# A change to a kernel

A Trainium2 kernel in raw Bass. Each change is traced through the code before it is run; then its result is given, and at the end why.

## The inputs

From the reference program:

~~~python
kernel_name = 'mk_xattn_ffn_d2_seqx_r4_6bf1f6'
~~~

The reference program's inputs, by name, type and shape:

~~~text
x: float32 [16, 128, 512]
ctx_2048: float32 [16, 128, 512]
L0_xattn_Wi: float32 [1536, 16]
L0_xattn_bi: float32 [16]
L0_xattn_Wf: float32 [1536, 16]
L0_xattn_bf: float32 [16]
L0_xattn_ln_scale: float32 [512]
L0_ffn_rms_weight: float32 [512]
L0_ffn_router_w: float32 [512, 8]
L0_ffn_w_gate: float32 [8, 512, 256]
L0_ffn_w_up: float32 [8, 512, 256]
L0_ffn_w_down: float32 [8, 256, 512]
L0_ffn_sw_gate: float32 [512, 256]
L0_ffn_sw_up: float32 [512, 256]
L0_ffn_sw_down: float32 [256, 512]
L1_xattn_q_w: float32 [512, 2048]
L1_xattn_q_b: float32 [2048]
L1_xattn_k_w: float32 [512, 2048]
L1_xattn_k_b: float32 [2048]
L1_xattn_v_w: float32 [512, 2048]
L1_xattn_v_b: float32 [2048]
L1_xattn_ki_w: float32 [512, 2048]
L1_xattn_ki_b: float32 [2048]
L1_xattn_vi_w: float32 [512, 2048]
L1_xattn_vi_b: float32 [2048]
L1_xattn_o_w: float32 [2048, 512]
L1_xattn_o_b: float32 [512]
L1_xattn_nq_s: float32 [2048]
L1_xattn_nkt_s: float32 [2048]
L1_xattn_nki_s: float32 [2048]
L1_ffn_weight: float32 [512, 512]
L1_ffn_bias: float32 [512]
~~~

## The kernel

This version passes the check below. Parts that the changes do not touch are left out, as marked.

~~~python
from contextlib import ExitStack
import numpy as np
import concourse.bass as bass
from concourse import mybir
F32 = mybir.dt.float32
F32R = mybir.dt.float32r
BF16 = mybir.dt.bfloat16
U32 = mybir.dt.uint32
ALU = mybir.AluOpType
ACT = mybir.ActivationFunctionType
AX = mybir.AxisListType.X
P = 128
B, S, D = 16, 128, 512
T = B * S
C = D // P
GB = 4
G = B // GB
N = GB * S
H0, DH0 = 16, 32
E, F = 8, 256
FC = F // P
TILES = 2 * T // P + E - 1
H1, DH1 = 16, 128
INNER = H1 * DH1
# ... lines 25 to 34 stand in the diff
LAST_LATE = []
LATE_BANKS = [2, 3, 0, 1]
class Own:
    def __init__(self, eng, sem):
        self.eng, self.sem, self.base, self.done, self.i, self.per = eng, sem, 0, 0, 0, 0
    def enter(self, i, per):
        self.base, self.done, self.i, self.per = self.base + self.done, 0, i, per
    def leave(self, trips):
        assert self.done == self.per, (self.done, self.per)
        self.base, self.done, self.i, self.per = self.base + trips * self.per, 0, 0, 0
    def __call__(self, ins):
        ins.then_inc(self.sem, 1)
        self.done += 1
        self.eng.wait_ge(self.sem, self.i * self.per + (self.base + self.done))
class Phase:
# ... lines 50 to 64 left out
    def sb(self, name, shape, dt=F32):
        return self.stack.enter_context(self.nc.sbuf_tensor(f"{self.name}_{name}", shape, dt))
    def sem(self, name):
        self.sems.append(self.nc.alloc_semaphore(name=f"{self.name}_{name}"))
        return self.sems[-1]
# ... lines 70 to 81 left out
        self.nc, self.K = nc, K
# ... lines 83 to 118 left out
def values_and_gates(nc, K, M, A, E1, x_split, lead, trail, a, v_dram, tail_dram, split_dram, xn_dram, ct_dram, g_dram):
    with Phase(nc, "values") as ph:
        sb, sem = ph.sb, ph.sem
        QUADS = H1 // 4
        FOURS = [(q, g) for q in range(QUADS) for g in range(G) if (q, g) not in DEFERRED + [TAIL] + LAST_LATE]
        OF = [(q, g * GB + b) for q, g in FOURS for b in range(GB)]
        UNITS = len(OF)
# ... lines 126 to 133 left out
        raw = A.gmax[:, 2:4, :].rearrange("p k n -> p (k n)").rearrange("p (c n) -> p c n", c=C)
# ... lines 135 to 143 left out
        bias = sb("bias", [64, 1])
# ... lines 145 to 160 left out
        product, even_done, odd_done = sem("product"), sem("even_done"), sem("odd_done")
# ... lines 162 to 166 left out
        fmin_done, fabs_done, exp_done, sp_done = sem("fmin_done"), sem("fabs_done"), sem("exp_done"), sem("sp_done")
# ... lines 168 to 172 left out
        ps = K.ps
# ... lines 174 to 176 left out
        def _(sp):
# ... lines 178 to 183 left out
            w_dram = a["L1_xattn_vi_w"]
# ... lines 185 to 460 left out
        def _(pe):
# ... lines 462 to 499 left out
            def gates_ctx(g):
                cols = slice(g * N, (g + 1) * N)
# ... lines 502 to 547 left out
        ins = three_passes(nc, ps[:, TAIL_BANKS[b], :], split[:, 1, 0, c, rows], split[:, 1, 1, c, rows], tail_w[:, 0, c],
                           tail_w[:, 1, c], c == 0, c == C - 1)
    return ins
def heads_and_keys(nc, K, M, A, E1, tail_dram, tail_w, tail_v, ctx_dram, ln_scale, xn_dram, ct_dram, g_dram, split_dram, w_dram, b_dram, k_dram, rk):
    PER = H0
    PAIRS = PER // 2
# ... lines 554 to 557 left out
    UNITS = PER * G
    with Phase(nc, "heads") as ph:
        sb, sem = ph.sb, ph.sem
# ... lines 561 to 570 left out
        raw = sb("raw", [P, 2, C, 2 * P])
# ... lines 572 to 576 left out
        total = sb("total", [P, T])
# ... lines 578 to 582 left out
        abs_done, mean_done, centred, sq_done, var_done, std_done, fac_done, norm_done, scale_done, res_done = (
            sem("abs_done"), sem("mean_done"), sem("centred"), sem("sq_done"), sem("var_done"), sem("std_done"),
            sem("fac_done"), sem("norm_done"), sem("scale_done"), sem("res_done"))
# ... lines 586 to 589 left out
        product, key_done, ksq_done, total_blank, total_done = (
            sem("product"), sem("key_done"), sem("ksq_done"), sem("total_blank"), sem("total_done"))
        sums, rk_done = sem("sums"), sem("rk_done")
# ... lines 593 to 620 left out
        EARLY = (G - 1) * GB
        block = ph.block()
        ps = K.ps
# ... lines 624 to 1086 left out
            def keys(g, m):
                u = unit_number(g, m)
                if m == 0:
                    pe.wait_ge(split_loaded, (g + 1) * 2 * C * 16)
                pe.wait_ge(wt_done, u + 1)
                if from_unit(g, m, 2):
                    pe.wait_ge(ksq_done, u - 1)
                part = lambda k, c: split[:, bass.ds(half(g), 1), k, c, :].rearrange("p a n -> p (a n)")
                for c in range(C):
                    ins = three_passes(nc, ps[:, 6 + m % 2, :], wl[:, m % 2, c, :], wt[:, m % 2, c, :], part(0, c),
                                       part(1, c), c == 0, c == C - 1)
                ins.then_inc(product, 1)
# ... lines 1099 to 1120 left out
def mlstm(nc, K, E1, x_split, a, tail_dram, tail_w, tail_v, v_dram, split_dram, ct_dram, k_dram, rk):
    xn_dram = nc.dram_tensor("xn_turned", [C, P, T], F32).ap()
    g_dram = nc.dram_tensor("running_max", [H0 * T], F32).ap()
    with Phase(nc, "mlstm") as ph:
        M, A = Gates(), Ahead()
        M.nat = ph.sb("nat", [P, 2, G, GB, H0])
        A.ctx, A.kT = ph.sb("ctx", [P, GB, D]), ph.sb("kT", [P, C, N])
        A.q, A.gmax = ph.sb("q", [P, 2, N]), ph.sb("gmax", [P, 4, 2 * N])
        A.out = E1.raw[:, 0:4 * GB * DH1].rearrange("p (k b d) -> p k b d", k=4, b=GB)
        A.v_stored = ph.sem("v_stored")
        A.loaded_ctx = ph.sem("loaded_ctx")
        A.g_ring = [ph.sem(f"g_ring{k}") for k in range(4)]
        A.q_ring = [ph.sem(f"q_ring{k}") for k in range(2)]
        A.kT_ring = [ph.sem(f"kT_ring{c}") for c in range(C)]
# ... lines 1135 to 1140 left out
    sb, sem = ph.sb, ph.sem
# ... lines 1142 to 1144 left out
    row = sb("row", [P, B])
# ... lines 1146 to 1150 left out
    before = sb("before", [P, P])
# ... lines 1152 to 1160 left out
    at = sb("at", [P, 2, B])
# ... lines 1162 to 1164 left out
    both_done, counted = sem("both_done"), sem("counted")
# ... lines 1166 to 1185 left out
        own = Own(dve, own_dve)
# ... lines 1187 to 1248 left out
    E1.raw, E1.raw_loaded = outer.sb("raw", [P, SHARED]), outer.sem("raw_loaded")
# ... lines 1250 to 1253 left out
    E1.scale, E1.rw = inner.sb("scale", [P, B]), inner.sb("rw", [P, C, E])
    E1.loaded, E1.small_loaded = inner.sem("loaded"), inner.sem("small_loaded")
# ... lines 1256 to 1258 left out
def turned_and_shared(nc, K, R, E1, tail_w, tail_v, v_dram, lead, trail, normal, logits, rows_dram, gate_up_dram, rk, rk_dram):
    UP, DOWN = C * F, 2 * C * F
    GU = C * 2 * F
    EARLY = (G - 1) * GB
    with Phase(nc, "shared") as ph:
        sb, sem = ph.sb, ph.sem
# ... lines 1265 to 1285 left out
        ps = K.ps
# ... lines 1287 to 1449 left out
        def _(pe):
# ... lines 1451 to 1477 left out
            def up(u):
                cols = slice(u * N, (u + 1) * N)
# ... lines 1480 to 1529 left out
def routed_experts(nc, K, R, E1, rows_dram, hid_dram, y_dram, weights, parked, parked_raw, ct_dram, v_w):
    GU, DN = C * 2 * F, FC * D
    HALF = GU // 2
# ... lines 1533 to 1536 left out
    with Phase(nc, "routed") as ph:
        sb, sem = ph.sb, ph.sem
# ... lines 1539 to 1544 left out
        raw = [E1.raw[:, 0:GU], sb("raw", [P, GU])[:]]
# ... lines 1546 to 1575 left out
        ps = K.ps
# ... lines 1577 to 1591 left out
        LAST = ((TILES - 1) // 4, (TILES - 1) % 4)
# ... lines 1593 to 1652 left out
        def _(pool):
            def cut_by_pool(to, src, n):
                cols = [slice(k * 512, (k + 1) * 512) for k in range(src.shape[-1] // 512)]
# ... lines 1656 to 1696 left out
        def _(act):
            nc.scalar.activation(K.scrap[:], K.ones[:, 0:1], ACT.Silu)
            def cut_piece(c):
                cols = slice(c * 2 * F, (c + 1) * 2 * F)
                nc.scalar.activation(w[:, 0, 0, cols], raw[0][:, cols], ACT.Copy).then_inc(lead_piece, 1)
            def cut_gate_up(e):
                act.wait_ge(raw_loaded[e % 2], (e // 2 + 1) * 32)
                for k in range(2):
                    cols = slice(k * HALF, (k + 1) * HALF)
                    nc.scalar.activation(w[:, e, 0, cols], raw[e % 2][:, cols], ACT.Copy).then_inc(lead_cut, 1)
            def lead_of(t):
# ... lines 1708 to 1712 left out
                for c in range(C):
                    ins = nc.scalar.activation(lead[:, par, c, :], ps[:, par, c * P:(c + 1) * P], ACT.Copy,
                                               scale=wcol[:, c:c + 1])
# ... lines 1716 to 1790 left out
        def _(dve):
            def cut_piece(c):
                cols = slice(c * 2 * F, (c + 1) * 2 * F)
# ... lines 1794 to 1796 left out
            def cut_gate_up(e):
                for k in range(2):
                    cols = slice(k * HALF, (k + 1) * HALF)
# ... lines 1800 to 1865 left out
        def _(pe):
# ... lines 1867 to 1931 left out
            for n in range(TILES):
                t = (n // 4, n % 4)
                down_product(t, expert_of(t))
                if n == 1:
                    turn_hidden(LAST)
            pe.wait_ge(parked_trail, 2 * C)
            for c in range(C):
                ins = three_passes(nc, ps[:, LATE_BANKS[0], :], parked[:, 0, 0, c, 0:S], parked[:, 0, 1, c, 0:S],
# ... lines 1940 to 1946 stand in the diff
    HEADS_RING = 3
    RING = 4
    with Phase(nc, "queries") as ph:
        sb, sem = ph.sb, ph.sem
# ... lines 1951 to 1961 left out
        raw = [sb("raw", [P, C, W2])[:], A.rkb[:].rearrange("p k n -> p (k n)").rearrange("p (c n) -> p c n", c=C)]
        wl = sb("wl", [P, EARLY, C, W2], F32R)
        bias = sb("bias", [P, H1])
        sq = sb("sq", [P, 2, N])
        total = sb("total", [P, T])
# ... lines 1967 to 1973 left out
        wl_done, wt_done, product, head_done, sq_done, total_done = (
            sem("wl_done"), sem("wt_done"), sem("product"), sem("head_done"), sem("sq_done"), sem("total_done"))
        q_stored = [sem(f"q_stored{k}") for k in range(HEADS_RING)]
        tern_loaded, abs_done, tern_sum, scaled, edged, low_done, tern_done, tern_turned, tern_copied, tern_stored = (
            sem("tern_loaded"), sem("abs_done"), sem("tern_sum"), sem("scaled"), sem("edged"), sem("low_done"),
            sem("tern_done"), sem("tern_turned"), sem("tern_copied"), sem("tern_stored"))
        small_loaded, wo_loaded, wo_lead, wo_trail, bias_done = (
# ... lines 1981 to 1986 stand in the diff
        LATE = [(i, b) for i in range(len(DEFERRED)) for b in range(GB)]
        BEFORE_TURN = 7
# ... lines 1989 to 1991 left out
        def trail(g, c):
            return rows_split[:, g, 1, c, :]
# ... lines 1994 to 1999 stand in the diff
        for g in range(G - 1):
            through = max(u for u, (h, of) in enumerate(UNITS) if of == g) + 1
            CUTS[through], CUTS[through + 1] = (4 * g, 4 * g + 1), (4 * g + 2, 4 * g + 3)
        LAST = [max(u for u, (h, g) in enumerate(UNITS) if h // 2 == p) for p in range(PAIRS)]
# ... lines 2004 to 2007 left out
        def _(sp):
# ... lines 2009 to 2030 left out
            for u, (h, g) in enumerate(UNITS):
# ... lines 2032 to 2037 left out
                if u == 24:
                    sp.wait_ge(late_stored, 16 * len(DEFERRED))
                    sp.dma_start(tern, tern_w.rearrange("(c p) i -> p c i", p=P)).then_inc(tern_loaded, 16)
# ... lines 2041 to 2044 left out
                if u == 44:
                    sp.wait_ge(tern_copied, C)
                    sp.dma_start(tern_dram, low.rearrange("p c d -> p (c d)")).then_inc(tern_stored, 16)
# ... lines 2048 to 2054 stand in the diff
                    for k in range(HEADS_RING):
                        sp.wait_ge(q_stored[k], 16 * len(range(k, 4, HEADS_RING)))
                    for j in range(4):
                        sp.dma_start(q_ahead[:, j, :], q_dram[j, :, 0:N]).then_inc(q_loaded, 16)
                sp.wait_ge(head_done, u + 1)
                sp.dma_start(q_dram[h, :, g * N:(g + 1) * N], head[:, u % HEADS_RING, :]).then_inc(q_stored[u % HEADS_RING], 16)
            sp.wait_ge(small_loaded, 16 * sum(late == 0 for *_, late in A.loads))
# ... lines 2062 to 2069 stand in the diff
                if b >= RING:
                    pool.wait_ge(acc_done, b - RING + 1)
                for j in range(2):
                    nc.gpsimd.indirect_dma_start(
                        out=y[:, b % RING, j, :], out_offset=None, in_=y_dram,
                        in_offset=bass.IndirectOffsetOnAxis(ap=R.slot[:, j, b:b + 1], axis=0)
                    ).then_inc(fetched[b % RING], 16)
            for p in range(EARLY, PAIRS):
                pool.wait_ge(raw_loaded[p % 2], 16 * (p // 2 + 1))
                pool.wait_ge(product, LAST[p - EARLY] + 1)
# ... lines 2080 to 2090 left out
        def _(act):
# ... lines 2092 to 2097 left out
            def root(g):
                act.wait_ge(aggregated, g + 1)
                nc.scalar.activation(K.rstd[:, g * GB:(g + 1) * GB], K.mv[:, g * GB:(g + 1) * GB, 1], ACT.Sqrt,
                                     bias=K.eps5[:, 0:1]).then_inc(rooted, 1)
# ... lines 2102 to 2126 left out
            for u, (h, g) in enumerate(UNITS):
# ... lines 2128 to 2140 left out
                for i in CUTS.get(u, ()):
                    act.wait_ge(wo_loaded, 16 * len(A.pieces))
                    nc.scalar.activation(wo[:, i, 0], A.raw[:, i], ACT.Copy).then_inc(wo_lead, 1)
                if u == 33:
                    act.wait_ge(tern_loaded, 16)
                    nc.scalar.activation(low, tern, ACT.Abs, accum_out=rows[:]).then_inc(abs_done, 1)
                if u in (40, 42):
# ... lines 2148 to 2156 stand in the diff
                for k in range(2):
                    dve.wait_ge(wl_done, 2 * p + k + 1)
                    nc.vector.tensor_tensor(wt[:, p % EARLY, 2 * k:2 * k + 2, :], raw[p % 2][:, 2 * k:2 * k + 2, :],
# ... lines 2160 to 2213 left out
            for u in range(len(UNITS)):
                g, k = divmod(u, FIRST_HEADS)
                ahead = g + 1 < G
# ... lines 2217 to 2219 left out
                if ahead and k == GB - 1:
                    normalise(g + 1)
                for t in TURNS.get(u, ()):
                    turn_trail(t)
                for i in CUTS.get(u, ()):
# ... lines 2225 to 2230 stand in the diff
                    dve.wait_ge(tern_sum, 1)
                    nc.vector.tensor_scalar(L.scale[:], ps[:, 6, 0:1], 1.0 / (D * D), None, ALU.mult).then_inc(scaled, 1)
                    dve.wait_ge(scaled, 1)
                    nc.vector.tensor_scalar(edge[:, 0:1], L.scale[:], 1e-10, 0.5, ALU.add, ALU.mult)
                    nc.vector.tensor_scalar(edge[:, 1:2], L.scale[:], 1e-10, -0.5, ALU.add, ALU.mult).then_inc(edged, 1)
                    dve.wait_ge(edged, 1)
                    nc.vector.tensor_scalar(low, tern, edge[:, 1:2], None, ALU.is_lt).then_inc(low_done, 1)
                if u == 37:
# ... lines 2239 to 2247 stand in the diff
            def turn(t):
                g, c = divmod(t, C)
# ... lines 2250 to 2271 left out
            def group_sums(g):
                pe.wait_ge(total_done, max(v for v, unit in enumerate(UNITS) if unit[1] == g) + 1)
                for b in range(g * GB, (g + 1) * GB):
                    ins = nc.tensor.matmul(ps[:, 6, b:b + 1], total[:, b * S:(b + 1) * S], K.ones[:, 0:1],
                                           start=True, stop=True)
                return ins
            for u, (h, g) in enumerate(UNITS):
# ... lines 2279 to 2290 left out
                ins.then_inc(product, 1)
                for t in TURNS.get(u, ()):
                    turn(t)
                if u == 34:
                    pe.wait_ge(abs_done, 1)
                    nc.tensor.matmul(ps[:, 6, 0:1], K.ones[:], rows[:], start=True, stop=True).then_inc(tern_sum, 1)
                if u in (39, 41):
# ... lines 2298 to 2300 left out
                    for c in ((0, 1) if u == 39 else (2, 3)):
                        for o in range(C):
                            ins = nc.tensor.transpose(ps[:, 6 + c % 2, o * P:(o + 1) * P], tern[:, o, c * P:(c + 1) * P],
# ... lines 2304 to 2311 stand in the diff
    A = Weights()
    A.raw = ph.sb("raw", [P, H1, D])
    A.kcol, A.qcol, A.vbias = (ph.sb(n, [P, H1]) for n in ("kcol", "qcol", "vbias"))
    A.obias = ph.sb("obias", [P, D])
    A.rkb = ph.sb("rkb", [P, 2, N])
    A.k, A.v = ph.sb("k", [P, 4, N]), ph.sb("v", [P, 4, GB, DH1])
    A.pieces = [(A.raw[:, 2 * k:2 * k + 2], o_w[2 * k * P:2 * (k + 1) * P, :].rearrange("(h p) d -> p h d", p=P))
                for k in range(H1 // 2)]
    A.loads = [(A.obias[:], o_b.partition_broadcast(P), False, 0),
               (A.rkb[:, 0, :], rk_dram[0:N].partition_broadcast(P), False, 3),
               (A.k[:], k_dram[0:4, :, 0:N].rearrange("h p t -> p h t"), False, 2),
# ... lines 2323 to 2355 stand in the diff
        prob_T, probT_done, mixed, ol_done, ot_done, final, acc_done = (
            sem("prob_T"), sem("probT_done"), sem("mixed"), sem("ol_done"), sem("ot_done"), sem("final"), sem("acc_done"))
        own_dve, row_done, held_sp, held_act = sem("own_dve"), sem("row_done"), sem("held_sp"), sem("held_act")
        def group(it):
            return it >> 2 if isinstance(it, int) else within(nc, it >> 2, G - 1)
# ... lines 2361 to 2372 left out
        def ahead(it, par, j, d, step):
            q, k = divmod(j + d, 4)
            if not isinstance(it, int) or 0 <= it + q < IT:
                step(it + q, (par + q) % 2, k)
# ... lines 2377 to 2380 left out
        tern_loaded, staged, rows_turned, lead_done, trail_done, product, y_done, stored = (
            sem("tern_loaded"), sem("staged"), sem("rows_turned"), sem("lead_done"), sem("trail_done"),
            sem("product"), sem("y_done"), sem("stored"))
        early, late = slice(0, EARLY), slice(EARLY, B)
        block = ph.block()
        ps = K.ps
        @block.sync
        def _(sp):
# ... lines 2389 to 2401 left out
            def load_rkb(g):
                sp.dma_start(rkb[:, bass.ds(half(g), 1), :].rearrange("p a n -> p (a n)"),
                             rk_dram[bass.ds(g * N, N)].partition_broadcast(P)).then_inc(rkb_loaded, 16)
            def loads(it):
                for j in range(4):
                    sp.wait_ge(kn_done, (it - 1) * 4 + j + 1)
# ... lines 2408 to 2410 left out
                    if not (isinstance(i, int) and i == 0):
                        sp.wait_ge(scores, (i - 1) * 4 + m + 1)
# ... lines 2413 to 2415 left out
                    if not (isinstance(i, int) and i == 0):
                        sp.wait_ge(mixed, (i - 1) * 4 + m + 1)
# ... lines 2418 to 2423 stand in the diff
                loads(g * QUADS)
                load_rkb(within(nc, (g + 1) & (G - 1), G - 1))
                for it in range(1, QUADS):
                    loads(g * QUADS + it)
            sp.wait_ge(scores, (IT - 2) * 4 + 4)
# ... lines 2429 to 2433 left out
            sp.dma_start(tern_bias[:], L.bias_dram.partition_broadcast(P)).then_inc(tern_bias_loaded, 16)
            sp.wait_ge(scores, IT * 4)
            sp.dma_start(ternT.rearrange("p c d -> p (c d)").bitcast(F32), tern_dram).then_inc(tern_loaded, 16)
# ... lines 2437 to 2441 left out
        def _(pool):
# ... lines 2443 to 2448 left out
            pool.wait_ge(wot_done, H1 - CUT)
            pool.sem_inc(wo_ready, 1 + IT - QUADS)
            pool.wait_ge(tern_bias_loaded, 16)
            for g in range(G - 1):
                for b in range(g * GB, (g + 1) * GB):
# ... lines 2454 to 2456 left out
                    nc.gpsimd.tensor_tensor(K.x[:, b, :], K.x[:, b, :], tern_bias[:], ALU.add).then_inc(tern_bias_done, 1)
            pool.wait_ge(staged, 1)
            for b in range(EARLY, B):
                pool.wait_ge(tern_bias_done, b)
# ... lines 2461 to 2468 stand in the diff
                act.wait_ge(max_done, n + 1)
                ph.hold(act, held_act)
                for b in range(GB):
                    ins = nc.scalar.activation(prob[:, j % 2, b, :], ps[:, j % 2, b * S:(b + 1) * S], ACT.Exp,
                                               bias=row[:, j % 2, 1, b:b + 1], scale=rq[:, bass.ds(g * GB + b, 1)],
                                               accum_out=row[:, j % 2, 2, b:b + 1])
                ins.then_inc(exp_done, 1)
            def turned(it, j):
                act.wait_ge(prob_T, it * 4 + j + 1)
                nc.scalar.activation(probT[:, j % 2, :], ps[:, 2 + j % 2, :], ACT.Copy).then_inc(probT_done, 1)
            def head(it, par, j):
                act.wait_ge(mixed, it * 4 + j + 1)
                ph.hold(act, held_act)
                nc.scalar.activation(ol[:, par, j, :], ps[:, 4 + j % 2, :], ACT.Identity,
                                     bias=vbias[:, bass.ds(quad_of(it) * 4 + j, 1)]).then_inc(ol_done, 1)
            def weight_lead(i):
# ... lines 2485 to 2496 stand in the diff
            head(IT - 1, 1, 3)
            act.wait_ge(shifted, 1)
            act.wait_ge(wo_ready, QUADS)
            for b in range(EARLY):
                nc.scalar.activation(L.normal[:, b, :], K.x[:, b, :], ACT.Identity, scale=K.rstd[:, b:b + 1],
                                     bias=L.shift[:, b:b + 1]).then_inc(normal_done, 1)
# ... lines 2503 to 2508 left out
            nc.scalar.activation(K.rstd[:, late], K.mv[:, late, 1], ACT.Sqrt, bias=K.eps5[:, 0:1]).then_inc(late_root, 1)
            for g in range(1, G):
                leads(g)
        @block.vector
# ... lines 2513 to 2520 stand in the diff
                if j == 0 and not (isinstance(it, int) and it < QUADS):
                    dve.wait_ge(rkb_loaded, group(it) * 16)
                nc.vector.scalar_tensor_tensor(kn[:, j % 2, :], k[:, j, :], kcol[:, bass.ds(quad_of(it) * 4 + j, 1)],
                                               rkb[:, bass.ds(half(group(it)), 1), :].rearrange("p a n -> p (a n)"), ALU.mult, ALU.mult).then_inc(kn_done, 1)
            def peak(it, j):
                n = it * 4 + j
                dve.wait_ge(scores, n + 1)
                r = row[:, j % 2]
                nc.vector.tensor_reduce(r[:, 0], ps[:, j % 2, :].rearrange("p (b s) -> p b s", b=GB), AX, ALU.max
                                        ).then_inc(row_done, 1)
                dve.wait_ge(row_done, n + 1)
                nc.vector.scalar_tensor_tensor(r[:, 1], r[:, 0], -1.0, rq[:, bass.ds(group(it) * GB, GB)], ALU.mult,
                                               ALU.mult).then_inc(max_done, 1)
            def divide(it, j):
                n = it * 4 + j
                dve.wait_ge(exp_done, FIRST + n + 1)
                r = row[:, j % 2]
                nc.vector.reciprocal(r[:, 3], r[:, 2]).then_inc(sum_done, 1)
                dve.wait_ge(sum_done, n + 1)
                nc.vector.tensor_tensor(prob[:, j % 2], prob[:, j % 2], r[:, 3].unsqueeze(2).broadcast_to([P, GB, S]),
                                        ALU.mult).then_inc(prob_done, 1)
            def rest(it, par, j):
                dve.wait_ge(ol_done, it * 4 + j + 1)
                nc.vector.scalar_tensor_tensor(ot[:, par, j, :], ps[:, 4 + j % 2, :], vbias[:, bass.ds(quad_of(it) * 4 + j, 1)],
                                               ol[:, par, j, :].bitcast(F32), ALU.add, ALU.subtract).then_inc(ot_done, 1)
            def add(it, b):
                dve.wait_ge(final, FIRST + it * GB + b + 1)
                dve.wait_ge(acc_done, FIRST + it * GB + b)
                xb = K.x[:, bass.ds(group(it) * GB + b, 1), :].rearrange("p a d -> p (a d)")
                nc.vector.tensor_tensor(xb, xb, ps[:, 6 + b % 2, :], ALU.add).then_inc(acc_done, 1)
            def body(it, par):
                for j in range(4):
                    ahead(it, par, j, -6, lambda i, p, k: add(i, k))
                    ahead(it, par, j, 3, lambda i, p, k: keys(i, k))
# ... lines 2555 to 2560 stand in the diff
                            for b in (2 * slot, 2 * slot + 1):
                                row_stats.batch(b)
                        if slot == 6:
                            dve.wait_ge(row_stats.summed, EARLY)
# ... lines 2565 to 2576 stand in the diff
            own(nc.vector.reciprocal(K.rstd[:, early], K.rstd[:, early]))
            nc.vector.scalar_tensor_tensor(L.shift[:], K.mv[:, early, 0], -1.0, K.rstd[:, early], ALU.mult, ALU.mult
                                           ).then_inc(shifted, 1)
# ... lines 2580 to 2586 left out
            def finish(g):
                for b in range(g * GB, (g + 1) * GB):
                    dve.wait_ge(product, b + 1)
# ... lines 2590 to 2603 left out
            nc.vector.reciprocal(K.rstd[:, late], K.rstd[:, late]).then_inc(late_inverted, 1)
# ... lines 2605 to 2610 left out
            for g in range(G):
                finish(g)
                if g + 2 < G:
# ... lines 2614 to 2621 stand in the diff
                if not (isinstance(it, int) and it == 0):
                    pe.wait_ge(q_ring[j], it * 16)
                pe.wait_ge(kn_done, it * 4 + j + 1)
                if n_before(it, j):
                    pe.wait_ge(exp_done, FIRST + it * 4 + j - 1)
                for b in range(GB):
                    s = slice(b * S, (b + 1) * S)
                    ins = nc.tensor.matmul(ps[:, j % 2, s], q[:, j, s], kn[:, j % 2, s], start=True, stop=True)
                ins.then_inc(scores, 1)
            def turn_prob(it, j):
                pe.wait_ge(prob_done, it * 4 + j + 1)
                if n_before(it, j):
                    pe.wait_ge(probT_done, FIRST + it * 4 + j - 1)
# ... lines 2635 to 2637 left out
            def mix(it, j):
                pe.wait_ge(probT_done, FIRST + it * 4 + j + 1)
                if not (isinstance(it, int) and it == 0):
                    pe.wait_ge(v_ring[j], it * 16)
                if n_before(it, j):
                    pe.wait_ge(ot_done, FIRST + it * 4 + j - 1)
                for b in range(GB):
                    s = slice(b * S, (b + 1) * S)
# ... lines 2646 to 2651 stand in the diff
                if not isinstance(it, int) or it * GB + b >= 2:
                    pe.wait_ge(acc_done, FIRST + it * GB + b - 1)
                rows = slice(b * S, (b + 1) * S)
                for j in range(4):
                    w = bass.ds(quad_of(it) * 4 + j, 1)
                    ins = three_passes(nc, ps[:, 6 + b % 2, :], ol[:, par, j, rows], ot[:, par, j, rows],
                                       wol[:, w, :].rearrange("p a d -> p (a d)"),
                                       wot[:, w, :].rearrange("p a d -> p (a d)"), j == 0, j == 3)
                ins.then_inc(final, 1)
            def body(it, par):
                for j in range(4):
                    ahead(it, par, j, 2, lambda i, p, k: score(i, k))
# ... lines 2664 to 2671 stand in the diff
            def turn_rows(g):
                if g == G - 1:
                    pe.wait_ge(staged, 1)
# ... lines 2675 to 2714 left out
def two_layers(nc, a, out):
    q_dram = nc.dram_tensor("q_heads", [H1, P, T], F32).ap()
    k_dram = nc.dram_tensor("k_heads", [H1, P, T], F32).ap()
    split_dram = nc.dram_tensor("ctx_split", [2, C, P, T], F32).ap()
    v_dram = nc.dram_tensor("v_heads", [H1, S, B, DH1], F32).ap()
    rows_dram = nc.dram_tensor("sorted_rows", [(TILES + 1) * P, D], F32).ap()
    y_dram = nc.dram_tensor("sorted_y", [TILES * P, D], F32).ap()
    hid_dram = nc.dram_tensor("sorted_hidden", [TILES, P, F], F32).ap()
    rk_dram = nc.dram_tensor("rk_rows", [T], F32).ap()
    tern_dram = nc.dram_tensor("tern_turned", [P, C * D], F32).ap()
    ct_dram = nc.dram_tensor("ctx_turned", [C, P, T], F32).ap()
    parked = nc.alloc_sbuf_tensor_at("parked", [P, 1 + len(DEFERRED), 2, C, N], F32R, offset=PARKED)
    parked_raw = nc.alloc_sbuf_tensor_at("parked_raw", [P, 1 + len(DEFERRED), 2, C, N], F32, offset=PARKED)
    tail_dram = nc.dram_tensor("value_split", [2, C, P, N], F32).ap()
    tail_w = nc.alloc_sbuf_tensor_at("tail_w", [P, 2, C, N], F32R, offset=TAIL_W)
    tail_v = nc.alloc_sbuf_tensor_at("tail_v", [P, 4, GB, DH1], F32, offset=TAIL_V)
# ... lines 2731 to 2736 stand in the diff
        K = Kept()
        K.x = kept("x_kept", [P, B, D])
        K.ident, K.ones = kept("ident", [P, P]), kept("ones", [P, P])
        K.eps5, K.eps6 = kept("eps5", [P, 1]), kept("eps6", [P, 1])
        K.scrap = kept("scrap", [P, 1])
        rq, rk = kept("rq", [P, B]), kept("rk", [P, B])
        K.ps = stack.enter_context(nc.psum_tensor("banks", [P, 8, 512], F32))
        R = Routing()
        R.weight = kept("weight", [P, 2, B])
        R.slot = stack.enter_context(nc.sbuf_tensor("slot", [P, 2, B], U32))
        R.expert = stack.enter_context(nc.sbuf_tensor("expert", [P, TILES + 1], U32))
        K.stats, K.mv, K.rstd = kept("stats", [P, B, 6]), kept("mv", [P, B, 2]), kept("rstd", [P, B])
        setup(nc, K)
        routed_weights = [a[f"L0_ffn_w_{n}"] for n in ("gate", "up", "down")]
        with Phase(nc, "of_ffn") as outer:
            with Phase(nc, "of_shared") as inner:
                E1 = first_ffn_operands(outer, inner, a)
                mlstm(nc, K, E1, x_split, a, tail_dram, tail_w, tail_v, v_dram, split_dram, ct_dram, k_dram, rk)
                with Phase(nc, "of_x1") as ph:
                    lead, trail = operands(ph)
                    normal, logits = ph.sb("normal", [P, B, D]), ph.sb("logits", [P, B, E])
                    turned_and_shared(nc, K, R, E1, tail_w, tail_v, v_dram, lead, trail, normal, logits, rows_dram, routed_weights, rk, rk_dram)
            routed_experts(nc, K, R, E1, rows_dram, hid_dram, y_dram, routed_weights, parked, parked_raw,
# ... lines 2760 to 2773 stand in the diff
        'L0_ffn_rms_weight', 'L0_ffn_router_w', 'L0_ffn_w_gate', 'L0_ffn_w_up', 'L0_ffn_w_down',
        'L0_ffn_sw_gate', 'L0_ffn_sw_up', 'L0_ffn_sw_down', 'L1_xattn_q_w', 'L1_xattn_q_b',
# ... lines 2776 to 2789 left out
~~~

## The check

Each version is built for the chip and then run in the instruction-level simulator with its race detector on. The run must end, and the outputs must be finite and agree with the reference within bounds. A version can fail by a data race, a semaphore race, a deadlock, NaN or inf, wrong values, a read of memory that it has not written, or a refusal by the build. The simulator fills memory that was never written with NaN and refuses most reads of bytes that still belong to an earlier tile.

## Change 1, to the kernel above

~~~diff
--- before.py
+++ after.py
@@ -25,10 +25,11 @@
 FAR = 1e30
 FIRST = 1
 DEFERRED = [(2, G - 1), (3, G - 1)]
-PARKED = 146016
+PARKED = 146144
 TAIL = (1, G - 1)
 TAIL_W, TAIL_V = 119328, 193568
-WO, Q_AHEAD = 129632, 195168
+WO, Q_AHEAD = 129760, 195296
+PROB = Q_AHEAD + 4 * N * 4
 X_LEAD, X_TRAIL = 115232, 59712
 TAIL_BANKS = [0, 1, 3, 7]
 TAIL_IN_HEADS = 3
@@ -1940,7 +1941,7 @@
                                    parked[:, 1, 0, c], parked[:, 1, 1, c], c == 0, c == C - 1)
             ins.then_inc(parked_product, 1)
             pe.wait_ge(parked_product, 1)
-def queries(nc, K, R, A, L, parked, wo, q_ahead, y_dram, w_dram, b_dram, q_dram, v_dram, rstd, tern_w, tern_dram):
+def queries(nc, K, R, A, L, parked, wo, q_ahead, prob, y_dram, w_dram, b_dram, q_dram, v_dram, rstd, tern_w, tern_dram):
     W2 = 2 * P
     FIRST_HEADS = 8
     EARLY = FIRST_HEADS // 2
@@ -1981,6 +1982,12 @@
             sem("small_loaded"), sem("wo_loaded"), sem("wo_lead"), sem("wo_trail"), sem("bias_done"))
         q_loaded = sem("q_loaded")
         sums, std_done, rq_done, ahead_loaded = sem("sums"), sem("std_done"), sem("rq_done"), sem("ahead_loaded")
+        kcol_done, kn_done, scores, row_done, max_done, exp_done, sum_done, prob_done = (
+            sem("kcol_done"), sem("kn_done"), sem("scores"), sem("row_done"), sem("max_done"), sem("exp_done"),
+            sem("sum_done"), sem("prob_done"))
+        A.q_stored, A.total = q_stored, total
+        kn = A.raw[:, 0:2, :]
+        row = K.row
         late_product, late_kept, late_stored = sem("late_product"), sem("late_kept"), sem("late_stored")
         block = ph.block()
         ps = K.ps
@@ -1994,6 +2001,8 @@
         UNITS = [(h, g) for g in range(G) for h in range(FIRST_HEADS)]
         UNITS += [(h, g) for h in range(FIRST_HEADS, H1 - 4) for g in range(G)]
         UNITS += [(h, g) for g in range(G) for h in range(H1 - 4, H1)]
+        KN, SCORED, PEAKS, EXPS, DIVIDED = {54: 0, 55: 1}, {57: 0, 58: 1}, {58: 0, 59: 1}, {59: 0, 62: 1}, {62: 0}
+        ROOTED = 56
         SUMMED = {len(UNITS) - 4 * (G - 1 - g) + 2: g for g in range(G - 1)}
         PAIRS = H1 // 2
         CUTS = {}
@@ -2048,7 +2057,6 @@
                 if u == 50:
                     sp.wait_ge(tern_stored, 16)
                     load_ahead(2)
-                if u == 54:
                     sp.wait_ge(wt_done, 2 * PAIRS)
                     load_ahead(3)
                     sp.wait_ge(product, LAST[5] + 1)
@@ -2062,8 +2070,6 @@
             sp.wait_ge(ahead_loaded, 16 * sum(late > 0 for *_, late in A.loads))
             sp.wait_ge(wo_loaded, 16 * len(A.pieces))
             sp.wait_ge(q_loaded, 16 * 4)
-            for k in range(HEADS_RING):
-                sp.wait_ge(q_stored[k], 16 * len(range(k, len(UNITS), HEADS_RING)))
         @block.gpsimd
         def _(pool):
             for b in range(B):
@@ -2148,9 +2154,21 @@
                     for c in ((0, 1) if u == 40 else (2, 3)):
                         act.wait_ge(tern_turned, c + 1)
                         nc.scalar.activation(low[:, c, :], ps[:, 6 + c % 2, :], ACT.Copy).then_inc(tern_copied, 1)
-            act.wait_ge(sums, 1)
-            nc.scalar.activation(rstd[:], ps[:, 6, 0:B], ACT.Sqrt, scale=1.0 / INNER, bias=K.eps6[:, 0:1]
-                                 ).then_inc(std_done, 1)
+                if u == ROOTED:
+                    act.wait_ge(sums, 1)
+                    nc.scalar.activation(rstd[:, 0:GB], ps[:, 6, 0:GB], ACT.Sqrt, scale=1.0 / INNER, bias=K.eps6[:, 0:1]
+                                         ).then_inc(std_done, 1)
+                    nc.scalar.activation(K.scrap[:], K.ones[:, 0:1], ACT.Exp)
+                if u in EXPS:
+                    j = EXPS[u]
+                    act.wait_ge(max_done, j + 1)
+                    act.wait_ge(product, LAST[5] + 1)
+                    for b in range(GB):
+                        ins = nc.scalar.activation(prob[:, j, b, :], ps[:, 4 + j, b * S:(b + 1) * S], ACT.Exp,
+                                                   bias=row[:, j, 1, b:b + 1], scale=rstd[:, b:b + 1],
+                                                   accum_out=row[:, j, 2, b:b + 1])
+                    ins.then_inc(exp_done, 1)
+            act.wait_ge(exp_done, len(EXPS))
         @block.vector
         def _(dve):
             def weight_trail(p):
@@ -2225,6 +2243,36 @@
                     dve.wait_ge(wo_lead, i + 1)
                     nc.vector.tensor_tensor(wo[:, i, 1], A.raw[:, i], wo[:, i, 0].bitcast(F32), ALU.subtract
                                             ).then_inc(wo_trail, 1)
+                if u == 52:
+                    dve.wait_ge(small_loaded, 16 * sum(late == 0 for *_, late in A.loads))
+                    nc.vector.scalar_tensor_tensor(A.kcol[:], A.kcol[:], DH1 ** -0.5, A.qcol[:], ALU.mult, ALU.mult
+                                                   ).then_inc(kcol_done, 1)
+                if u == ROOTED:
+                    dve.wait_ge(std_done, 1)
+                    nc.vector.reciprocal(rstd[:, 0:GB], rstd[:, 0:GB]).then_inc(rq_done, 1)
+                if u in KN:
+                    j = KN[u]
+                    dve.wait_ge(ahead_loaded, 16 * sum(late > 0 for *_, late in A.loads))
+                    dve.wait_ge(kcol_done, 1)
+                    dve.wait_ge(wo_trail, 2)
+                    nc.vector.scalar_tensor_tensor(kn[:, j, :], A.k[:, j, :], A.kcol[:, j:j + 1], A.rkb[:, 0, :], ALU.mult,
+                                                   ALU.mult).then_inc(kn_done, 1)
+                if u in PEAKS:
+                    j = PEAKS[u]
+                    dve.wait_ge(scores, j + 1)
+                    nc.vector.tensor_reduce(row[:, j, 0], ps[:, 4 + j, :].rearrange("p (b s) -> p b s", b=GB), AX, ALU.max
+                                            ).then_inc(row_done, 1)
+                    dve.wait_ge(row_done, j + 1)
+                    dve.wait_ge(rq_done, 1)
+                    nc.vector.scalar_tensor_tensor(row[:, j, 1], row[:, j, 0], -1.0, rstd[:, 0:GB], ALU.mult, ALU.mult
+                                                   ).then_inc(max_done, 1)
+                if u in DIVIDED:
+                    j = DIVIDED[u]
+                    dve.wait_ge(exp_done, j + 1)
+                    nc.vector.reciprocal(row[:, j, 3], row[:, j, 2]).then_inc(sum_done, 1)
+                    dve.wait_ge(sum_done, j + 1)
+                    nc.vector.tensor_tensor(prob[:, j], prob[:, j], row[:, j, 3].unsqueeze(2).broadcast_to([P, GB, S]),
+                                            ALU.mult).then_inc(prob_done, 1)
                 if u in (27, 33, 39, 45):
                     weight_trail({27: 4, 33: 5, 39: 6, 45: 7}[u])
                 if u == 35:
@@ -2239,9 +2287,11 @@
                     dve.wait_ge(low_done, 1)
                     nc.vector.scalar_tensor_tensor(tern, tern, edge[:, 0:1], low, ALU.is_gt, ALU.subtract
                                                    ).then_inc(tern_done, 1)
-            dve.wait_ge(std_done, 1)
-            nc.vector.reciprocal(rstd[:], rstd[:]).then_inc(rq_done, 1)
-            dve.wait_ge(rq_done, 1)
+            dve.wait_ge(sums, G - 1)
+            nc.vector.tensor_scalar(rstd[:, GB:(G - 1) * GB], ps[:, 6, GB:(G - 1) * GB], 1.0 / INNER, 1e-6, ALU.mult, ALU.add
+                                    ).then_inc(rq_done, 1)
+            dve.wait_ge(rq_done, 2)
+            dve.wait_ge(prob_done, len(DIVIDED))
             dve.wait_ge(wo_trail, 4 * (G - 1))
         @block.tensor
         def _(pe):
@@ -2304,8 +2354,17 @@
                                                       K.ident[:])
                         ins.then_inc(tern_turned, 1)
                 if u in SUMMED:
-                    group_sums(SUMMED[u])
-            group_sums(G - 1).then_inc(sums, 1)
+                    if SUMMED[u]:
+                        pe.wait_ge(std_done, 1)
+                    group_sums(SUMMED[u]).then_inc(sums, 1)
+                if u in SCORED:
+                    j = SCORED[u]
+                    pe.wait_ge(kn_done, j + 1)
+                    pe.wait_ge(q_loaded, 16 * 4)
+                    for b in range(GB):
+                        cols = slice(b * S, (b + 1) * S)
+                        ins = nc.tensor.matmul(ps[:, 4 + j, cols], q_ahead[:, j, cols], kn[:, j, cols], start=True, stop=True)
+                    ins.then_inc(scores, 1)
 class Weights:
     pass
 def attend_weights(ph, o_w, o_b, v_b, nq, nk, k_dram, v_dram, rk_dram):
@@ -2323,33 +2382,35 @@
                (A.v[:].rearrange("p h b e -> p h (b e)"), v_dram[0:4, :, 0:GB, :].rearrange("h l b e -> l h (b e)"), False, 2)]
     A.loads += [(t[:], d.rearrange("(h p) -> p h", p=P), True, 0) for t, d in ((A.kcol, nk), (A.qcol, nq), (A.vbias, v_b))]
     return A
-def attend_and_last(nc, K, A, L, wo, q_ahead, q_dram, k_dram, v_dram, rq, rk_dram, tern_dram, out):
+def attend_and_last(nc, K, A, L, wo, q_ahead, prob, q_dram, k_dram, v_dram, rq, rk_dram, tern_dram, out):
     QUADS = H1 // 4
     IT = G * QUADS
     EARLY = (G - 1) * GB
     with Phase(nc, "attend") as ph:
         sb, sem = ph.sb, ph.sem
         raw = A.raw
-        ol, kn, tern_bias = sb("ol", [P, 2, 4, N], F32R), sb("kn", [P, 2, N]), sb("tern_bias", [P, D])
+        ol, tern_bias, kn = sb("ol", [P, 2, 4, N], F32R), sb("tern_bias", [P, D]), sb("kn", [P, 2, N])
         assert nc.sbuf_base == WO, nc.sbuf_base
         sb("wo_room", [P, H1, 2, D], F32R)
         wol, wot = wo[:, :, 0, :], wo[:, :, 1, :]
         k, v = A.k, A.v
         assert nc.sbuf_base == Q_AHEAD, nc.sbuf_base
         sb("q_room", [P, 4, N])
-        q, prob = q_ahead, sb("prob", [P, 2, GB, S])
+        sb("prob_room", [P, 2, GB, S])
+        q = q_ahead
         kcol, qcol, vbias, obias = A.kcol, A.qcol, A.vbias, A.obias
         rkb = A.rkb
         probT = sb("probT", [P, 2, N])
         ot = sb("ot", [P, 2, 4, N], F32R)
-        row = sb("row", [P, 2, 4, GB])
+        row = K.row
         lead, trail = (w.rearrange("p (g c) n -> p g c n", g=G) for w in (wol, wot))
         ternT = q[:].bitcast(F32R)
         q_ring = [sem(f"q_ring{j}") for j in range(4)]
         k_ring = [sem(f"k_ring{j}") for j in range(4)]
         v_ring = [sem(f"v_ring{j}") for j in range(4)]
         wol_done, wot_done, wo_ready, rkb_loaded = sem("wol_done"), sem("wot_done"), sem("wo_ready"), sem("rkb_loaded")
-        col_done = sem("col_done")
+        late_sums, late_mean, late_std, late_rq = sem("late_sums"), sem("late_mean"), sem("late_std"), sem("late_rq")
+        OPENED = 2
         CUT = H1 - 4
         kn_done, scores, max_done, exp_done, sum_done, prob_done = (
             sem("kn_done"), sem("scores"), sem("max_done"), sem("exp_done"), sem("sum_done"), sem("prob_done"))
@@ -2418,6 +2479,8 @@
                         ph.hold(sp, held_sp)
                         load_v(i, m)
             load_rkb(1)
+            for at, done in enumerate(A.q_stored):
+                sp.wait_ge(done, 16 * len(range(at, H1 * G, len(A.q_stored))))
             for it in range(1, QUADS):
                 loads(it)
             with sp.Fori(1, G) as g:
@@ -2461,8 +2524,8 @@
                 nc.gpsimd.tensor_tensor(K.x[:, b, :], K.x[:, b, :], tern_bias[:], ALU.add).then_inc(tern_bias_done, 1)
         @block.scalar
         def _(act):
-            for first in (exp_done, probT_done,):
-                act.sem_inc(first, FIRST)
+            act.sem_inc(exp_done, FIRST + OPENED)
+            act.sem_inc(probT_done, FIRST)
             nc.scalar.activation(K.scrap[:], K.ones[:, 0:1], ACT.Exp)
             def softmax(it, j):
                 n, g = it * 4 + j, group(it)
@@ -2485,12 +2548,16 @@
                 nc.scalar.activation(wol[:, i], raw[:, i], ACT.Copy).then_inc(wol_done, 1)
             def body(it, par):
                 for j in range(4):
-                    ahead(it, par, j, 1, lambda i, p, k: softmax(i, k))
+                    if not (isinstance(it, int) and it * 4 + j == 0):
+                        ahead(it, par, j, 1, lambda i, p, k: softmax(i, k))
                     ahead(it, par, j, -1, head)
                     turned(it, j)
                     if isinstance(it, int) and it == 1:
                         weight_lead(CUT + j)
-            softmax(0, 0)
+                        if j == 1:
+                            act.wait_ge(late_mean, 1)
+                            nc.scalar.activation(rq[:, GB:B], rq[:, GB:B], ACT.Sqrt).then_inc(late_std, 1)
+                            nc.scalar.activation(K.scrap[:], K.ones[:, 0:1], ACT.Exp)
             blocks(act, body)
             act.wait_ge(early_agg, 1)
             nc.scalar.activation(K.rstd[:, early], K.mv[:, early, 1], ACT.Sqrt, bias=K.eps5[:, 0:1]).then_inc(early_root, 1)
@@ -2513,8 +2580,11 @@
         def _(dve):
             for first in (acc_done, ot_done,):
                 dve.sem_inc(first, FIRST)
+            for opened in (kn_done, row_done, max_done):
+                dve.sem_inc(opened, OPENED)
+            for opened in (sum_done, prob_done):
+                dve.sem_inc(opened, 1)
             own = Own(dve, own_dve)
-            own(nc.vector.scalar_tensor_tensor(kcol[:], kcol[:], DH1 ** -0.5, qcol[:], ALU.mult, ALU.mult))
             def keys(it, j):
                 if not (isinstance(it, int) and it == 0):
                     dve.wait_ge(k_ring[j], it * 16)
@@ -2555,6 +2625,10 @@
                     ahead(it, par, j, 2, lambda i, p, k: peak(i, k))
                     ahead(it, par, j, 1, lambda i, p, k: divide(i, k))
                     ahead(it, par, j, -1, rest)
+                    if isinstance(it, int) and it == 1 and j == 3:
+                        dve.wait_ge(late_std, 1)
+                        nc.vector.reciprocal(rq[:, GB:B], rq[:, GB:B]).then_inc(late_rq, 1)
+                        dve.wait_ge(late_rq, 1)
                     if isinstance(it, int) and it >= IT - 2:
                         slot = (it - IT + 2) * 4 + j
                         if slot < 6:
@@ -2565,12 +2639,12 @@
                             for b in range(EARLY):
                                 ins = nc.vector.bn_aggr(K.mv[:, b, :], K.stats[:, b, :])
                             ins.then_inc(early_agg, 1)
-            keys(0, 0)
-            keys(0, 1)
-            peak(0, 0)
+            for at in (1, 2):
+                dve.wait_ge(A.q_stored[at], 16 * len(range(at, H1 * G, len(A.q_stored))))
             keys(0, 2)
-            divide(0, 0)
-            peak(0, 1)
+            cols = slice((G - 1) * GB, B)
+            dve.wait_ge(late_sums, 1)
+            nc.vector.tensor_scalar(rq[:, cols], ps[:, 6, cols], 1.0 / INNER, 1e-6, ALU.mult, ALU.add).then_inc(late_mean, 1)
             blocks(dve, body)
             rest(IT - 1, 1, 3)
             dve.wait_ge(early_root, 1)
@@ -2614,8 +2688,8 @@
                     trails(g + 2)
         @block.tensor
         def _(pe):
-            for first in (final,):
-                pe.sem_inc(first, FIRST)
+            pe.sem_inc(final, FIRST)
+            pe.sem_inc(scores, OPENED)
             def n_before(it, j):
                 return not isinstance(it, int) or it * 4 + j >= 2
             def score(it, j):
@@ -2646,6 +2720,8 @@
                     ins = nc.tensor.matmul(ps[:, 4 + j % 2, s], v[:, j, b, :], probT[:, j % 2, s], start=True, stop=True)
                 ins.then_inc(mixed, 1)
             def output(it, par, b):
+                if isinstance(it, int) and it == 0 and b == 0:
+                    pe.wait_ge(late_mean, 1)
                 if b == 0:
                     pe.wait_ge(ot_done, FIRST + it * 4 + 4)
                     pe.wait_ge(wo_ready, it + 1)
@@ -2664,8 +2740,9 @@
                     turn_prob(it, j)
                     ahead(it, par, j, -1, lambda i, p, k: mix(i, k))
                     ahead(it, par, j, -5, output)
-            score(0, 0)
-            score(0, 1)
+            for b in range((G - 1) * GB, B):
+                ins = nc.tensor.matmul(ps[:, 6, b:b + 1], A.total[:, b * S:(b + 1) * S], K.ones[:, 0:1], start=True, stop=True)
+            ins.then_inc(late_sums, 1)
             blocks(pe, body)
             mix(IT - 1, 3)
             output(IT - 2, 0, 3)
@@ -2731,6 +2808,7 @@
     x_split = (nc.alloc_sbuf_tensor_at("x_lead", [P, 2, N], F32R, offset=X_LEAD),
                nc.alloc_sbuf_tensor_at("x_trail", [P, N], F32R, offset=X_TRAIL))
     q_ahead = nc.alloc_sbuf_tensor_at("q_ahead", [P, 4, N], F32, offset=Q_AHEAD)
+    prob = nc.alloc_sbuf_tensor_at("prob", [P, 2, GB, S], F32, offset=PROB)
     wo = nc.alloc_sbuf_tensor_at("wo", [P, H1, 2, D], F32R, offset=WO)
     with ExitStack() as stack:
         kept = lambda name, shape: stack.enter_context(nc.sbuf_tensor(name, shape, F32))
@@ -2760,14 +2838,15 @@
                            ct_dram, a["L1_xattn_vi_w"])
         L = LastWeights()
         L.scale, L.shift = kept("w_scale", [P, 1]), kept("row_shift", [P, (G - 1) * GB])
+        K.row = kept("attend_row", [P, 2, 4, GB])
         L.bias_dram = a["L1_ffn_bias"]
         with Phase(nc, "of_attend") as outer:
             A = attend_weights(outer, a["L1_xattn_o_w"], a["L1_xattn_o_b"], a["L1_xattn_vi_b"],
                                a["L1_xattn_nq_s"], a["L1_xattn_nki_s"], k_dram, v_dram, rk_dram)
-            queries(nc, K, R, A, L, parked, wo, q_ahead, y_dram, a["L1_xattn_q_w"], a["L1_xattn_q_b"], q_dram, v_dram, rq,
+            queries(nc, K, R, A, L, parked, wo, q_ahead, prob, y_dram, a["L1_xattn_q_w"], a["L1_xattn_q_b"], q_dram, v_dram, rq,
                     a["L1_ffn_weight"], tern_dram)
             L.normal = A.raw
-            attend_and_last(nc, K, A, L, wo, q_ahead, q_dram, k_dram, v_dram, rq, rk_dram, tern_dram, out)
+            attend_and_last(nc, K, A, L, wo, q_ahead, prob, q_dram, k_dram, v_dram, rq, rk_dram, tern_dram, out)
         Phase.clear_over(nc)
         nc.all_engine_barrier()
 _INS = ['x', 'ctx_2048', 'L0_xattn_Wi', 'L0_xattn_bi', 'L0_xattn_Wf', 'L0_xattn_bf', 'L0_xattn_ln_scale',
~~~

### Trace

1. Hunks in order.
- Constants: PARKED, WO and Q_AHEAD each rise by 128; PROB is new.
- `queries`: takes `prob`, adds eight semaphores, exports `A.q_stored` and `A.total`, sets `kn = A.raw[:, 0:2, :]` and `row = K.row`, and adds unit tables.
- SP: the u == 54 work moves to u == 50; the final q_stored waits go.
- ACT: root of group 0 at u = 56, two Exps at 59 and 62.
- DVE: kcol, keys, peaks, one divide, and a new tail.
- PE: sums increments three times; two scores go into banks 4 and 5.
- `attend_and_last`: tern_bias and kn swap places, prob becomes a room, opened counts are added, the last group's sums come late, the root is split, and the prologue shrinks.
- Top level: `prob` and `K.row` are allocated.

2. Space. K.row is 2*4*4*4 = 128 bytes, kept before `of_attend`, so later bases rise by 128. Attend: ol 16384 + tern_bias 2048 + kn 4096 = 22528 before WO = 129760, so the base is 107232. wo adds 65536, giving 195296 = Q_AHEAD. q takes 8192 to 203488 = PROB, then prob 4096 to 207584, probT 4096 to 211680, ot 16384 to 228064. Before, 195168 + 8192 + 4096 + 4096 + 16384 + row 128 = 228064. The end is unchanged and both asserts hold.

3. Parked. Its size is 3*2*4*512*4 = 49152, so 146144 + 49152 = 195296, again Q_AHEAD. It is also used in `routed_experts`, where K.row does not yet exist; there it moves up 128 relative to its neighbours. Whether anything sits in those upper 128 bytes is in left-out lines.

4. What does prob cover in queries? The printed order is raw 4096, wl 16384, bias 64, sq 4096, total 8192. If raw starts at 195296, q_ahead covers raw and wl slot 0, and prob covers wl slot 1 (pair 5). The start is inferred, but the waits agree with it: `sp.wait_ge(wt_done, 2 * PAIRS)` frees raw, and `product, LAST[5] + 1` = 48 frees pairs 4 and 5. ACT waits the same product count before Exp writes prob. Pairs 6 and 7 sit in slots 2 and 3, from 207584 on, untouched.

5. SP at u = 50. wt_done 16 needs weight_trail(7), at DVE u = 45. Product 48 precedes head_done 50, and the q_stored counts for heads 0 to 3 are old. No wait here depends on a later SP action.

6. Unit order: groups 0 to 3 take units 48–51, 52–55, 56–59 and 60–63. SUMMED = {54: 0, 58: 1, 62: 2}. PE sums group 0 at 54; ACT at 56 waits sums 1 and roots columns 0:4; DVE at 56 waits std_done and inverts. PE at 58 waits std_done before writing bank 6 again, so ACT's read and PE's write are apart. DVE reads bank 6 again only after sums reaches 3. The collision question on bank 6 is answered by those two waits.

7. Scores. DVE makes keys at 54 and 55 after ahead_loaded, kcol_done and wo_trail 2. CUTS begins with pieces 0 and 1, so both readers of A.raw[0:2] are done before kn overwrites them; wo_lead was waited before each trail. PE at 57 and 58 waits kn_done 1 and 2 and q_loaded 64. DVE peaks at 58 and 59 wait scores; ACT Exps at 59 and 62 wait max_done; DVE's divide at 62 waits exp_done 1. Each wait points back to an earlier unit on the other engine, so no cycle forms. The users of banks 4 and 5 among the unit products and turns are left out; nothing printed for units 57 onward names them.

8. Counts carried over. kn_done, row_done, max_done and scores start at 2; sum_done and prob_done at 1; exp_done at 3 = FIRST + 2. The first DVE body does divide(0,1): exp_done 3, then sum_done 2. keys(0,2) makes kn_done 3 for score(0,2), whose exp_done wait is 2. ACT skips softmax(0,1) only at it = 0, j = 0, and softmax(0,2) at j = 1 waits max_done 3. In the middle, score(1,0) waits exp_done 4, met by softmax(0,2). At the last unit, n = 63, peak waits scores 64: 2 opened plus 62 issued. The totals match.

9. Head buffers. The 22528 bytes before WO equal `wt`'s 16384 plus heads of 6144. If in that order, tern_bias takes head slot 0 and kn slots 1 and 2. DVE waits exactly q_stored[1] and [2] before `keys(0, 2)`; SP waits all three before loads(1) and tern_bias. Unit 63 uses slot 0. Full counts are awaited, which the Trainium skill's DMA page requires, as intermediate values prove nothing.

10. Do those semaphores survive the end of the queries phase? The clearing code in Phase is left out. If it cleared them on exit, SP and DVE would wait for ever or the clear would race. `Phase.clear_over` suggests a deferred clear of finished phases, but no printed line settles it.

11. A.total in attend. With the layout of step 4, total lies near 219936–228128, on ot's half for par = 1. Its last group is read by PE into bank 6 at the start, and DVE waits late_sums before `blocks`, so no rest() can overwrite it. Is unit 63's total finished? PE no longer waits total_done 64. If DVE writes it, the later rq_done 2 wait covers it on DVE's side, VectorE being a strict FIFO by the skill's PSUM page; PE still needs the phase-end barrier. If another engine does, the phase-end barrier must cover it too; that writer is left out.

12. Bank 6 in attend: DVE reads after late_sums, and output(0, b = 0) waits late_mean before writing. rq[:, 4:16] holds means: 4:12 from the queries tail, 12:16 from late_mean. ACT takes the root at it = 1, j = 1, after late_mean; DVE inverts at it = 1, j = 3 after late_std. The first use for group 1 is peak(4,0), reached from it = 3. ACT's point needs only peak(1,2) and divide(1,1), both issued by DVE at (1,0). No cycle, and 1/sqrt(sum/INNER + 1e-6) is unchanged.

13. Operands: all new PSUM accesses are fp32 by DVE, ACT or PE. Each new DVE op takes at most one PSUM tensor.

14. Weighing: no printed line yields a fault, and the overlays match the waits byte for byte. The riskiest new access is keys(0,2) writing over head slots still being stored, closed by DVE's waits on `A.q_stored[at]`. The residue is the lifetime of those semaphores and the unseen writer of total. The forecast is a pass.

Verdict before the run: it passes the check (chance of passing: 73 in 100).

### Result

The version passed the check. It also gave the right result on a Trainium2 chip.

## Why change 1 passed

A near version failed with a data race:

~~~text
RaceCondition: Single-core race (core 0)
WRITE(attend_kn) without proper synchronization with prior op READ(queries_head) that updates queries_q_stored0 to 352, but this WRITE only waited on queries_q_stored0 >= 336 since its last clear or decrement (576 increments before that are not counted). The prior op is SDMA packets on HWDGE queue of SP (qSPDynamicHW) engines 0,1,2,3,4,5,6,7,8,9,10,11,12,13,14,15 (#444 on engine 0).
[cut]
~~~

From that version to this one:

~~~diff
--- before.py
+++ after.py
@@ -2390,5 +2390,5 @@
         sb, sem = ph.sb, ph.sem
         raw = A.raw
-        ol, kn, tern_bias = sb("ol", [P, 2, 4, N], F32R), sb("kn", [P, 2, N]), sb("tern_bias", [P, D])
+        ol, tern_bias, kn = sb("ol", [P, 2, 4, N], F32R), sb("tern_bias", [P, D]), sb("kn", [P, 2, N])
         assert nc.sbuf_base == WO, nc.sbuf_base
         sb("wo_room", [P, H1, 2, D], F32R)
@@ -2640,4 +2640,6 @@
                                 ins = nc.vector.bn_aggr(K.mv[:, b, :], K.stats[:, b, :])
                             ins.then_inc(early_agg, 1)
+            for at in (1, 2):
+                dve.wait_ge(A.q_stored[at], 16 * len(range(at, H1 * G, len(A.q_stored))))
             keys(0, 2)
             cols = slice((G - 1) * GB, B)
~~~

The easiest place to break is the hand-over of the head ring. The change drops the final `q_stored` waits from the end of `queries`, so stores of `head` can still be reading SBUF when `attend` begins. Each head slot is 2048 bytes. A 16384-byte region matches `ol`, so the ring likely follows it.

In the near version `kn` came right after `ol`, so `keys(0, 2)` wrote `kn[:, 0]` over slot 0. Unit 63 uses slot 63 % 3 = 0, and its store is the 22nd on `q_stored[0]`: 22 * 16 = 352. The message names that pair, WRITE(attend_kn) against READ(queries_head), with only 336 (21 stores) waited for.

Here `tern_bias` takes slot 0 and `kn` takes slots 1 and 2. DVE waits for `A.q_stored[at]` with `at` in (1, 2), each the full 21 * 16 = 336, before `keys(0, 2)`. Slot 0 is next written by the `tern_bias` load on SP, which comes after SP's own wait for all three, `for at, done in enumerate(A.q_stored)`.

The rule is that an engine may overwrite a store's source only once it knows that the store has finished reading it, which a wait for that store's full count shows. It comes from the message, and the DMA page's rule on full completion counts agrees. The new order also spares DVE the wait for unit 63, the last store.

The trace in hindsight. The forecast was right. Step 9 decided it. It placed `kn` on head slots 1 and 2 and `tern_bias` on slot 0, and closed both with the DVE and SP waits. The near version's message supports the assumed order of 16384 bytes (`wt`), then heads, since `attend_kn` in the first place met `queries_head` on `q_stored0`.

Recounted and sound: the byte ends 195296, 203488 and 228064, SUMMED at 54, 58 and 62, and the opened counts.

Steps 3, 4, 7, 10 and 11 rested on left-out lines or inferred layout. The pass settles, for the simulator, step 10's doubt that the semaphores outlive `queries`. It also shows that the unseen users of banks 4 and 5 and the writer of `total` race with nothing in that run.

To carry over. When a phase's closing waits on DMA stores are moved into the next phase, map which new tensor lands on each ring slot, and check that its first writer waits for that slot's full store count, the last unit's slot above all.
